# A change to a kernel

A Trainium2 kernel in raw Bass. Each change is traced through the code before it is run; then its result is given, and at the end why.

## The inputs

From the reference program:

~~~python
kernel_name = 'mk_xattn_ffn_d1_seqx_r4_45e52d'
~~~

The reference program's inputs, by name, type and shape:

~~~text
x: float32 [16, 112, 1024]
ctx_4096: float32 [16, 375, 1024]
L0_xattn_wq: float32 [1024, 1024]
L0_xattn_wk: float32 [256, 1024]
L0_xattn_wv: float32 [256, 1024]
L0_xattn_wo: float32 [1024, 1024]
L0_xattn_ln_w: float32 [1024]
L0_ffn_weight: float32 [1024, 1024]
L0_ffn_bias: float32 [1024]
L0_ffn_gate_w: float32 [8, 1024]
L0_ffn_in_channel_scale: float32 [8, 1024]
L0_ffn_out_channel_scale: float32 [8, 1024]
~~~

## The kernel

This version passes the check below. Parts that the changes do not touch are left out, as marked.

~~~python
from contextlib import ExitStack
import numpy as np
import concourse.bass as bass
from concourse import mybir
F32 = mybir.dt.float32
F32R = mybir.dt.float32r
ALU = mybir.AluOpType
ACT = mybir.ActivationFunctionType
AX = mybir.AxisListType.X
P = 128
B, Q, D = 16, 112, 1024
K, KP = 375, 376
NH, NG, HD = 32, 8, 32
REP = NH // NG
NC = D // P
KC = 3
KCS = K // KC
# ... lines 18 to 21 left out
NE = 8
EPS = 1e-5
SCALE = float(HD) ** -0.5
VW = 2 * HD + 2
TT = 128
NT = T // TT
HALF = D // 2
NDB = B - 2
EROWS = 72
def f(ap):
    return ap.bitcast(F32)
def ctx_view(spare):
    return spare[:, 0:NC * KP].rearrange("p (c k) -> p c k", c=NC)
def phase_queries(nc, x, wq_t, ln_w, wkv_t, ctx_t, q_scr, ident, kv_hi, kv_lo, spare, c_in):
    with ExitStack() as ctx:
        sb = lambda n, s, d=F32: ctx.enter_context(nc.sbuf_tensor(n, s, d))
        sem = lambda n: ctx.enter_context(nc.semaphore(n))
        w_raw = sb("q_w_raw", [P, 2, D])
        raw = [w_raw[:, 0, :], w_raw[:, 1, :], spare[:, 0:D], spare[:, D:2 * D]]
# ... lines 41 to 44 left out
        x_n = sb("q_x_n", [Q, 2, D])
        stats = sb("q_stats", [Q, 2, 12])
        mv = sb("q_mv", [Q, 2, 2])
        rstd = sb("q_rstd", [Q, 2, 1])
# ... lines 49 to 54 left out
        xp = ctx.enter_context(nc.psum_tensor("q_xp", [P, 2, 512], F32))
# ... lines 56 to 64 left out
        xn_ready = sem("q_xn_ready")
        xp_ready = sem("q_xp_ready")
        xhi_ready = sem("q_xhi_ready")
        xlo_ready = sem("q_xlo_ready")
# ... lines 69 to 78 left out
        with nc.Block() as block:
# ... lines 80 to 130 left out
            def _(dve):
# ... lines 132 to 155 left out
                def split_x(b):
                    grp, t0 = b // GB, (b % GB) * Q
                    dve.wait_ge(xhi_ready, b + 1)
                    dst = xt_lo[grp % 2][:, :, t0:t0 + Q].rearrange("p (k c) t -> p k c t", k=2)
                    hi = f(xt_hi[grp % 2][:, :, t0:t0 + Q]).rearrange("p (k c) t -> p k c t", k=2)
                    src = xp[:, :, 0:4 * Q].rearrange("p k (c t) -> p k c t", c=4)
                    dve.tensor_tensor(dst, src, hi, ALU.subtract).then_inc(xlo_ready, 1)
# ... lines 163 to 191 left out
            def _(act):
                def split_w(i):
                    act.wait_ge(w_in[i % 4], 16 * (i // 4 + 1))
                    if i < NC:
                        act.activation(w_hi[:, i, :], raw[i % 4], ACT.Copy, scale=lnw[:, i:i + 1]).then_inc(whi_ready, 1)
                    else:
                        act.copy(kv_hi[:, kv_piece(i - NC), :],
                                 raw[i % 4].rearrange("p (c h) -> p c h", c=2)).then_inc(whi_ready, 1)
                def split_x(b):
                    grp, t0 = b // GB, (b % GB) * Q
                    act.wait_ge(xp_ready, b + 1)
                    if grp >= 2:
                        act.wait_ge(q_mm, NG * (grp - 1))
                    dst = xt_hi[grp % 2][:, :, t0:t0 + Q].rearrange("p (k c) t -> p k c t", k=2)
                    src = xp[:, :, 0:4 * Q].rearrange("p k (c t) -> p k c t", c=4)
                    act.copy(dst, src).then_inc(xhi_ready, 1)
# ... lines 208 to 212 left out
                for kind, i in steps():
                    if kind == "x":
                        split_x(i)
                    elif kind == "q":
# ... lines 217 to 219 left out
                        act.copy(q_hi[i % 4][:], qp[i % 4][:, 0:QG]).then_inc(qhi_ready, 1)
# ... lines 221 to 223 left out
            def _(pe):
                for kind, i in [("x", b) for b in range(GB)] + steps():
                    if kind == "x":
                        pe.wait_ge(xn_ready, i + 1)
                        if i >= 1:
                            pe.wait_ge(xlo_ready, i)
                        for c in range(NC):
                            mm = pe.transpose(xp[:, c // 4, (c % 4) * Q:(c % 4 + 1) * Q],
                                              x_n[:, i % 2, c * P:(c + 1) * P], ident[0:Q, 0:Q])
                        mm.then_inc(xp_ready, 1)
                    elif kind == "q":
                        grp, g = i // NG, i % NG
                        if g == 0:
                            pe.wait_ge(xlo_ready, GB * (grp + 1))
                        if i >= 4:
                            pe.wait_ge(qlo_ready, i - 3)
                        for c in range(NC):
# ... lines 241 to 247 left out
                            mm = pe.matmul(out, wl, xh, start=False, stop=(c == NC - 1))
                        mm.then_inc(q_mm, 1)
def tile_views(spare):
    return [spare[:, i * D:(i + 1) * D].rearrange("p (c t) -> p c t", c=NC) for i in range(3)]
def load_attention(sp, views, o_scr, r_scr, t0, at_in, reps=range(REP)):
    a, b, r1 = views
    for r in reps:
        rows = slice(HD * r, HD * r + HD)
        sp.dma_start(a[rows, :, :], o_scr[0:HD, :, r, bass.ds(t0, TT)]).then_inc(at_in, 16)
        sp.dma_start(b[rows, :, :], o_scr[HD:2 * HD, :, r, bass.ds(t0, TT)]).then_inc(at_in, 16)
        sp.dma_start(r1[rows, :, :], r_scr[:, :, r, bass.ds(t0, TT)].broadcast_to([HD, NC, TT])).then_inc(at_in, 16)
# ... lines 259 to 261 left out
def phase_attention(nc, ctx_t, q_scr, o_scr, ident, w_hi, w_lo, wo_raw, spare, c_in, wo_t, r_scr, w_in, at_in):
    with ExitStack() as ctx:
        sb = lambda n, s, d=F32: ctx.enter_context(nc.sbuf_tensor(n, s, d))
        ps = lambda n, s: ctx.enter_context(nc.psum_tensor(n, s, F32))
        sem = lambda n: ctx.enter_context(nc.semaphore(n))
# ... lines 267 to 299 left out
        neg_ready = sem("a_neg_ready")
# ... lines 301 to 310 left out
        den_in = sem("a_den_in")
        den_rec = sem("a_den_rec")
# ... lines 313 to 317 left out
        def schedule(eng, emit):
            for n in range(-3, PEEL):
                emit(n, n, n % 2, 0)
            with eng.Fori(PEEL // 2, PEEL // 2 + LOOPS) as j:
                emit(None, 2 * j, 0, j)
                emit(None, 2 * j + 1, 1, j)
            for n in range(PEEL + 2 * LOOPS, B):
                emit(n, n, n % 2, 0)
        def on(static, ahead):
            return static is None or 0 <= static + ahead < B
# ... lines 328 to 350 left out
        NDEN = NDB * Q // 4
        den = spare[:, 2 * D:2 * D + NDEN]
        o_tok = o_scr.rearrange("v g r b q -> v g r (b q)")
        with nc.Block() as block:
            @block.sync
            def _(sp):
                def prefetch(s, g):
# ... lines 358 to 360 left out
                    if s == B - 2 and g == 1:
                        for i in range(2):
                            sp.wait_ge(o_out[i], 16 * NDB * NG // 2)
                        sp.dma_start(den, denominators(o_tok, 2 * HD, 0, NDB)).then_inc(den_in, 16)
                    if s == B - 2 and g == 5:
                        sp.wait_ge(den_rec, 1)
                        sp.dma_start(denominators(r_scr, 0, 0, NDB), den).then_inc(r_out, 16)
# ... lines 368 to 391 left out
                def emit(s, n, par, j):
                    for g in range(NG):
                        if g >= 2 and on(s, 0):
                            sp.wait_ge(o_ready, NG * n + g - 1)
                            store_o(n, g - 2)
                        if g < 2 and on(s, -1):
                            sp.wait_ge(o_ready, NG * n + g - 1)
                            store_o(n - 1, NG - 2 + g)
                        if g == 0 and on(s, 1):
                            if on(s, -1):
                                sp.wait_ge(b_mm, NG * n)
                            load_q(n + 1, 1 - par, 1)
                            sp.wait_ge(k_lo_ready, 2 * (n + 1) + 2)
                            stack_k(1 - par, 1)
                        if g == 2 and on(s, 3) and s != -3:
                            sp.wait_ge(c_hi_ready, 4 * (n + 3))
                            sp.wait_ge(c_lo_ready, 4 * (n + 3))
                            sp.dma_start(c_raw, ctx_t[n + 3]).then_inc(c_in, 16)
                        if g == 1 and on(s, 0):
                            sp.wait_ge(t_ready, 2 * (n + 1))
                            shift(par, 1)
                        if g == 4 and on(s, 2):
                            if on(s, 0):
                                sp.wait_ge(b_mm, NG * n + 4)
                            load_q(n + 2, par, 0)
                            sp.wait_ge(k_lo_ready, 2 * (n + 2) + 1)
                            stack_k(par, 0)
                        if g == 6 and on(s, 1):
                            sp.wait_ge(t_ready, 2 * (n + 1) + 1)
                            shift(1 - par, 0)
                        prefetch(s, g)
                schedule(sp, emit)
# ... lines 424 to 429 left out
            def _(pe):
                def scores_rows(s, b, par, jj, g, p):
# ... lines 432 to 436 left out
                    elif g > 0:
                        pe.wait_ge(a_max, 2 * g + p - 1)
                    for i in range(2):
                        r = 2 * p + i
                        mm = pe.matmul(row_banks(s, p)[0:Q, i, 0:KP], q_st[par][0:96, g, r * Q:(r + 1) * Q],
                                       k_st[par][0:96, g, :], start=True, stop=True)
                    mm.then_inc(a_mm, 1)
                def scores_cols(s, b, par, g):
# ... lines 445 to 450 left out
                    for c in range(KC):
                        mm = pe.matmul(b_ps[0:KCS, c, 0:REP * Q], k_st[par][:, g, c * KCS:(c + 1) * KCS],
                                       q_st[par][:, g, :], start=True, stop=True)
                    mm.then_inc(b_mm, 1)
                def pv(s, b, par, g):
# ... lines 456 to 460 left out
                    for c in range(KC):
                        w = v_st[par][:, c, g, :]
                        pe.matmul(o_ps[0:VW, 0:REP * Q], w, p_hi[g % 2][:, c, :], start=(c == 0), stop=False)
                        mm = pe.matmul(o_ps[0:VW, 0:REP * Q], w, p_lo[g % 2][:, c, :], start=False, stop=(c == KC - 1))
                    mm.then_inc(pv_mm, 1)
                def max_turn(s, b, h, bank):
                    pe.wait_ge(neg_ready, 2 * b + h + 1)
                    pe.transpose(bank[0:32, 0:Q], neg_max[:, h, :], ident[0:Q, 0:Q]).then_inc(t_mm, 1)
                def v_part(s, n, par, job, part):
# ... lines 470 to 472 left out
                    if part == 0:
                        if job == 0 and s == 0:
                            pe.wait_ge(k_lo_ready, 2 * (n + 1) + 1)
                        elif job == 0 and s != -2:
# ... lines 477 to 481 left out
                        elif job == 2:
                            pe.wait_ge(t_ready, 2 * n + 2)
                    cpar = 0 if s == -2 else 1 - par
                    for st in range(8 * part, 8 * part + 8):
# ... lines 486 to 490 left out
                        mm = pe.matmul(v_bank(par, job)[0:KCS, 0:NG * HD], a, w, start=(st == 0), stop=(st == 23))
                    if part == 2:
                        mm.then_inc(v_mm, 1)
                def k_part(s, n, par, job, part):
                    if not on(s, 2):
                        return
                    if part == 0 and job == 0:
                        if on(s, 0):
                            pe.wait_ge(t_ready, 2 * n + 2)
                        elif s == -1:
# ... lines 501 to 506 left out
                    for st in range(8 * part, 8 * part + 8):
# ... lines 508 to 512 left out
                        mm = pe.matmul(k_bank(par, job)[:, 0:KP], w, a, start=(st == 0), stop=(st == 23))
                    if part == 2:
                        mm.then_inc(k_mm, 1)
# ... lines 516 to 520 left out
                def emit(s, n, par, j):
                    if s == -1:
                        pe.wait_ge(ones_ready, 4)
                    for g in range(NG):
                        if on(s, 1) and not on(s, 0):
                            scores_rows(None if s is None else s + 1, n + 1, 1 - par, pair(s, par, j, 1), g, 0)
                        if g == 1 and on(s, 0):
                            pe.wait_ge(k_lo_ready, 2 * (n + 2) if on(s, 1) else 2 * B)
                            pe.wait_ge(t_ready, 2 * n + 1)
                            max_turn(s, n, 1, ring[1 - par])
                        if g == 6 and on(s, 1):
                            pe.wait_ge(v_lo_ready, KC if s == -1 else KC * (n + 1) + 2)
                            max_turn(s, n + 1, 0, ring[par])
                        if on(s, 0):
                            scores_cols(s, n, par, g)
                            if on(s, 1) and g != 2:
                                scores_rows(None if s is None else s + 1, n + 1, 1 - par, pair(s, par, j, 1), g, 0)
                        if g >= 2 and on(s, 0):
                            pv(s, n, par, g - 2)
                        if g < 2 and on(s, -1):
                            pv(None if s is None else s - 1, n - 1, 1 - par, NG - 2 + g)
                        if on(s, 0) and on(s, 1) and g == 2:
                            scores_rows(None if s is None else s + 1, n + 1, 1 - par, pair(s, par, j, 1), g, 0)
                        kv_piece(s, n, par, 2 * g)
                        if on(s, 1):
                            scores_rows(None if s is None else s + 1, n + 1, 1 - par, pair(s, par, j, 1), g, 1)
                        kv_piece(s, n, par, 2 * g + 1)
                schedule(pe, emit)
# ... lines 549 to 551 left out
            def _(dve):
                for i in range(2):
                    dve.memset(f(v_st[i][:, :, :, 2 * HD:VW]), 1.0).then_inc(ones_ready, 1)
                def row_maxima(s, b, g, p):
                    dve.wait_ge(a_mm, 16 * b + 2 * g + p + 1)
                    dve.tensor_reduce(row_max[:, g // 4, (g % 4) * 4 + 2 * p:(g % 4) * 4 + 2 * p + 2],
                                      row_banks(s, p)[0:Q, 0:2, 0:K], AX, ALU.max).then_inc(a_max, 1)
                def negate(s, b, h):
# ... lines 560 to 562 left out
                    dve.tensor_scalar(neg_max[:, h, 0:16].bitcast(F32R), row_max[:, h, :], -1.0, None, ALU.mult).then_inc(neg_step, 1)
                    dve.wait_ge(neg_step, 2 * b + h + 1)
                    dve.scalar_tensor_tensor(out=neg_max[:, h, 16:32], in0=row_max[:, h, :], scalar=-1.0,
                                             in1=neg_max[:, h, 0:16], op0=ALU.mult, op1=ALU.subtract).then_inc(neg_ready, 1)
# ... lines 567 to 571 left out
                def split_p(s, b, g):
# ... lines 573 to 576 left out
                    if s == B - 1:
# ... lines 578 to 580 left out
                        dve.tensor_tensor(p_lo[g % 2][:], p_f[g % 2][:], f(p_hi[g % 2][:]), ALU.subtract).then_inc(p_lo_ready, 1)
                def split_v(s, n, par, job):
                    b = v_batch(s, n)
                    if b is not None:
# ... lines 585 to 587 left out
                        dve.tensor_tensor(v[:, job, :, HD:2 * HD], src, f(v[:, job, :, 0:HD]),
                                          ALU.subtract).then_inc(v_lo_ready, 1)
                def split_k(b, bank, job):
                    dve.wait_ge(k_hi_ready, 2 * b + job + 1)
                    dve.tensor_tensor(k_lo[:, job, :], bank[:, 0:KP], f(k_hi[:, job, :]),
                                      ALU.subtract).then_inc(k_lo_ready, 1)
                def split_ctx(b, par, h):
                    dve.wait_ge(c_hi_ready, 4 * b + h + 1)
                    cs = slice(2 * h, 2 * h + 2)
                    dve.tensor_tensor(c_lo[par][:, cs, :], c_raw[:, cs, :], f(c_hi[par][:, cs, :]), ALU.subtract).then_inc(c_lo_ready, 1)
                def emit(s, n, par, j):
                    for g in range(NG):
# ... lines 600 to 612 left out
                        if s == B - 2 and g == 4:
                            dve.wait_ge(den_in, 16)
                            dve.reciprocal(den, den).then_inc(den_rec, 1)
# ... lines 616 to 621 left out
                        if on(s, 1):
                            row_maxima(None if s is None else s + 1, n + 1, g, 1)
                            if g == 3:
                                negate(None if s is None else s + 1, n + 1, 0)
                            if g == 7:
                                negate(None if s is None else s + 1, n + 1, 1)
# ... lines 628 to 635 left out
                schedule(dve, emit)
            @block.gpsimd
            def _(pool):
                for i in range(2):
                    pool.memset(f(k_st[i][96:98, :, :]), 1.0).then_inc(ones_ready, 1)
                def emit(s, n, par, j):
                    for g in range(NG):
                        if on(s, 0) and s != B - 1:
                            pool.wait_ge(p_hi_ready, NG * n + g + 1)
                            pool.tensor_tensor(p_lo[g % 2][:], p_f[g % 2][:], f(p_hi[g % 2][:]), ALU.subtract).then_inc(p_lo_ready, 1)
                schedule(pool, emit)
            @block.scalar
            def _(act):
                def exponentials(s, b, g):
# ... lines 650 to 652 left out
                    act.activation(p_f[g % 2][:], b_ps[0:KCS, :, 0:REP * Q], ACT.Exp, scale=SCALE).then_inc(exp_ready, 1)
                def take_o(s, b, g):
# ... lines 655 to 657 left out
                    act.copy(o_sb[g % 2][:], o_ps[0:VW, 0:REP * Q]).then_inc(o_ready, 1)
                def take_v(s, n, par, job):
                    b = v_batch(s, n)
                    if b is not None:
# ... lines 662 to 665 left out
                        act.copy(v_st[0 if s == -2 else 1 - par][:, job, :, 0:HD], src).then_inc(v_hi_ready, 1)
                def take_k(s, b, par, jj, job):
# ... lines 668 to 670 left out
                    act.copy(k_hi[:, job, :], k_bank(par, job)[:, 0:KP]).then_inc(k_hi_ready, 1)
                def split_ctx(s, b, par, h):
# ... lines 673 to 676 left out
                    act.copy(c_hi[par][:, cs, :], c_raw[:, cs, :]).then_inc(c_hi_ready, 1)
                def emit(s, n, par, j):
                    ahead = lambda k: None if s is None else s + k
                    for g in range(NG):
                        if on(s, 0):
                            exponentials(s, n, g)
                        if g >= 2 and on(s, 0):
                            take_o(s, n, g - 2)
                        if g < 2 and on(s, -1):
                            take_o(ahead(-1), n - 1, NG - 2 + g)
                        if g in (1, 4, 6):
                            take_v(s, n, par, (1, 4, 6).index(g))
                        if g in (3, 7) and on(s, 2):
                            take_k(ahead(2), n + 2, par, pair(s, par, j, 3), (3, 7).index(g))
                        for q, k in ctx_splits(s, g):
                            split_ctx(ahead(k), n + k, (par + k) % 2, q)
                schedule(act, emit)
                take_o(B - 1, B - 1, NG - 2)
                take_o(B - 1, B - 1, NG - 1)
def phase_output(nc, x, wf_t, bias, gate_t, in_scale, out_scale, o_scr, r_scr, out, ident, wo_raw, spare,
                 w_in, at_in):
    with ExitStack() as ctx:
        sb = lambda n, s, d=F32: ctx.enter_context(nc.sbuf_tensor(n, s, d))
        ps = lambda n, s: ctx.enter_context(nc.psum_tensor(n, s, F32))
        sem = lambda n: ctx.enter_context(nc.semaphore(n))
        two = range(2)
        wo_hi = sb("o_wo_hi", [P, NC, D], F32R)
# ... lines 704 to 709 stand in the diff
        a_first, b_t, r_t = tile_views(spare)
        a_t = [a_first, sb("o_a_t1", [P, NC, TT])]
        den = sb("o_den_last", [P, (B - NDB) * Q // 4])
        a_hi = [sb(f"o_a_hi{i}", [P, NC, TT], F32R) for i in two]
        a_lo = [sb(f"o_a_lo{i}", [P, NC, TT], F32R) for i in two]
        x_in = [sb(f"o_x_in{i}", [TT, D]) for i in two]
# ... lines 716 to 734 stand in the diff
        rden = sb("o_rden", [TT, 1])
        route = sb("o_route", [TT, EROWS])
        route_t = sb("o_route_t", [EROWS, TT], F32R)
        w_ps = ps("o_w_ps", [P, 2, HALF])
        x_ps = ps("o_x_ps", [P, 2, HALF])
        f_ps = ps("o_f_ps", [P, 2, HALF])
        o_ps = ps("o_o_ps", [P, HALF])
# ... lines 742 to 748 stand in the diff
        scales_in = [sem(f"o_scales_in{i}") for i in two]
        xin = [sem(f"o_xin{i}") for i in two]
        out_done = sem("o_out_done")
        wf_v = wf_t.rearrange("(c p) h -> c p h", p=P)
        PEEL, LOOPS = 3, 5
        def schedule(eng, emit, first=-1):
            for n in range(first, PEEL):
                emit(n, n, n % 2)
            with eng.Fori(PEEL // 2, PEEL // 2 + LOOPS) as j:
                emit(None, 2 * j + 1, 1)
                emit(None, 2 * j + 2, 0)
            for n in range(PEEL + 2 * LOOPS, NT + 2):
                emit(n, n, n % 2)
        def on(static, ahead):
            return static is None or 0 <= static + ahead < NT
        def past(static, ahead, least):
            return static is None or static + ahead >= least
        def slot(static, n, par, ahead):
            return (static + ahead) // 2 if static is not None else None
        chunks = lambda ap: ap.rearrange("p k (c t) -> p (k c) t", c=NC // 2)
        with nc.Block() as block:
            @block.sync
            def _(sp):
                sp.dma_start(gate[:], gate_t).then_inc(S["small_in"], 16)
                sp.dma_start(bias_b[:], bias.rearrange("(a d) -> a d", a=1).broadcast_to([P, D])).then_inc(S["small_in"], 16)
                def load_wf(c):
                    sp.wait_ge(S["w_lo_ready"], c + 1)
                    sp.dma_start(raw[c], wf_v[c]).then_inc(w_in[c], 16)
                def load_scales(i, src):
                    if i == 0:
                        sp.wait_ge(S["zero_ready"], 1)
                    else:
                        sp.wait_ge(S["scale_ready"], 1)
                    for r in range(3):
                        sp.dma_start(s_raw[32 * r:32 * r + NE, :], src).then_inc(scales_in[i], 16)
                def emit(s, n, par):
                    if on(s, 1):
                        if past(s, 0, 0):
                            sp.wait_ge(S["at_ready"], n + 1)
                            sp.sem_inc(S["waited_sp"], 1)
                        if past(s, -1, 0):
                            sp.wait_ge(S["alo_ready"], n)
                        t0 = (n + 1) * TT
                        if s != -1:
                            load_attention(sp, (a_t[1 - par], b_t, r_t), o_scr, r_scr, t0, at_in)
                        if past(s, -1, 0):
                            sp.wait_ge(S["x1_ready"], 2 * n)
# ... lines 796 to 812 stand in the diff
                pool.wait_ge(S["small_in"], 2 * 16)
                def emit(s, n, par):
                    if on(s, 1) and s != -1:
                        pool.wait_ge(S["ahi_ready"], n + 2)
                        if past(s, 0, 1):
                            pool.wait_ge(S["w_mm"], 2 * n)
                        pool.tensor_tensor(a_lo[1 - par][:], a_t[1 - par][:], f(a_hi[1 - par][:]),
                                           ALU.subtract).then_inc(S["alo_ready"], 1)
                    if on(s, 0):
                        pool.wait_ge(S["var_ready"], n + 1)
                        pool.tensor_tensor(rstd[:], var[:], half_pow[:], ALU.pow).then_inc(S["rstd_ready"], 1)
                    if on(s, -2):
# ... lines 825 to 839 stand in the diff
                schedule(pool, emit)
                pool.wait_ge(out_done, 16 * NT)
            @block.tensor
            def _(pe):
                def wo_chunk(par, c, h):
                    hs = slice(HALF * h, HALF * (h + 1))
                    pe.matmul(w_ps[:, h, :], a_hi[par][:, c, :], wo_hi[:, c, hs], start=(c == 0), stop=False)
                    pe.matmul(w_ps[:, h, :], a_hi[par][:, c, :], wo_lo[:, c, hs], start=False, stop=False)
                    return pe.matmul(w_ps[:, h, :], a_lo[par][:, c, :], wo_hi[:, c, hs], start=False, stop=(c == NC - 1))
                def wo(s, n, par, h, between=None):
                    if h == 0:
                        pe.wait_ge(S["alo_ready"], n + 1)
                    if past(s, 0, 1):
                        pe.wait_ge(S["x1_ready"], 2 * n - 1 + h)
                    for c in range(NC):
                        if c == NC // 2 and between:
                            between()
                        mm = wo_chunk(par, c, h)
                    mm.then_inc(S["w_mm"], 1)
                def wo_first():
                    pe.wait_ge(S["alo_ready"], 1)
                    for c in range(NC):
                        pe.wait_ge(S["w_lo_ready"], c + 1)
                        for h in range(2):
                            mm = wo_chunk(0, c, h)
                            if c == NC - 1:
                                mm.then_inc(S["w_mm"], 1)
                def turn_routes(s, m):
                    pe.wait_ge(S["route_ready"], m + 1)
                    pe.transpose(s_ps[0:EROWS, 0:TT], route[:], ident[:]).then_inc(S["rt_mm"], 1)
# ... lines 870 to 875 stand in the diff
                    mm.then_inc(S["is_mm"], 1)
                def scale_out(s, m, h):
                    if not (h == 0 and s is not None and s == 2):
                        pe.wait_ge(S["osc_ready"], 2 * m + h)
                    pe.matmul(o_ps[:], route_t[:], s_out[:, HALF * h:HALF * (h + 1)], start=True, stop=True).then_inc(S["os_mm"], 1)
                def turn_x(s, m):
                    pe.wait_ge(S["xn_ready"], m + 1)
                    if s is None or s >= 2:
                        pe.wait_ge(S["xs_ready"], m)
                    for c in range(NC):
# ... lines 886 to 896 stand in the diff
                        pe.wait_ge(S["xslo_ready"], m + 1)
                    if s is None or s > 2:
                        pe.wait_ge(S["y_ready"], 2 * m - 1 + h)
                    hs = slice(HALF * h, HALF * (h + 1))
                    for c in range(NC):
                        if c == NC // 2 and between:
                            between()
                        if s == 2 and h == 0:
                            pe.wait_ge(S["sign_ready"], c + 1)
                        pe.matmul(f_ps[:, h, :], xs_hi[:, c, :], sign[:, c, hs], start=(c == 0), stop=False)
                        mm = pe.matmul(f_ps[:, h, :], xs_lo[:, c, :], sign[:, c, hs], start=False, stop=(c == NC - 1))
                    mm.then_inc(S["f_mm"], 1)
# ... lines 909 to 915 stand in the diff
                    if s == 0:
                        wo_first()
                    elif on(s, 0):
                        wo(s, n, par, 0, routes)
                    elif routes:
                        routes()
                    if on(s, -2):
                        if s == 2:
                            pe.wait_ge(S["scale_ready"], 2)
                        scale_in(s, n - 2)
                        scale_out(s, n - 2, 0)
                    if on(s, 0) and s != 0:
                        wo(s, n, par, 1)
                    if on(s, -1):
                        turn_x(s, n - 1)
                    if on(s, -2):
                        scale_out(s, n - 2, 1)
                        ffn(s, n - 2, 0)
                    if on(s, -1):
                        logits(s, n - 1, 1 - par)
                    if on(s, -2):
                        ffn(s, n - 2, 1, turned)
                    elif turned:
                        turned()
                pe.wait_ge(S["small_in"], 2 * 16)
                schedule(pe, emit)
            @block.scalar
            def _(act):
                def signs(half):
                    for c in range(4 * half, 4 * half + 4):
                        act.wait_ge(w_in[c], 32)
                        act.activation(sign[:, c, :], raw[c], ACT.Sign).then_inc(S["sign_ready"], 1)
                def emit(s, n, par):
                    if on(s, 1):
                        act.wait_ge(S["at_ready"], n + 2)
                        if past(s, 0, 1):
                            act.wait_ge(S["w_mm"], 2 * n)
                            act.wait_ge(S["alo_ready"], n)
                        act.copy(a_hi[1 - par][:], a_t[1 - par][:]).then_inc(S["ahi_ready"], 1)
                    if s == 1:
                        act.wait_ge(S["sign_ready"], NC)
                    if on(s, -2):
                        act.wait_ge(S["os_mm"], 2 * (n - 2) + 1)
                        if past(s, -2, 1):
                            act.wait_ge(S["y_ready"], 2 * (n - 2))
                        act.copy(osc[:, 0:HALF], o_ps[:]).then_inc(S["osc_ready"], 1)
                        act.wait_ge(S["xs_ready"], n - 1)
                        if past(s, -2, 1):
                            act.wait_ge(S["f_mm"], 2 * (n - 2))
# ... lines 965 to 985 stand in the diff
                signs(0)
                act.wait_ge(scales_in[1], 3 * 16)
                act.copy(s_out[:], s_raw).then_inc(S["scale_hi"], 1)
                signs(1)
                schedule(act, emit, 1)
            @block.vector
            def _(dve):
                def split_scales(i):
                    st = (s_in, s_out)[i]
                    dve.wait_ge(S["scale_hi"], i + 1)
                    dve.tensor_tensor(st[64:EROWS, :], s_raw[64:EROWS, :], f(st[64:EROWS, :]), ALU.subtract).then_inc(S["scale_ready"], 1)
                def combine(s, m, par):
                    dve.wait_ge(at_in, 3 * REP * 16 * (m + 1))
                    dve.tensor_tensor(a_t[par][:], a_t[par][:], b_t[:], ALU.add).then_inc(S["sum_ready"], 1)
                def normalise_a(s, m, par):
                    dve.wait_ge(S["sum_ready"], m + 1)
                    dve.tensor_tensor(a_t[par][:], a_t[par][:], r_t[:], ALU.mult).then_inc(S["at_ready"], 1)
                def add_x(s, m, par, jj, h):
                    hs = slice(HALF * h, HALF * (h + 1))
                    dve.wait_ge(S["w_mm"], 2 * m + h + 1)
                    if h == 0:
# ... lines 1007 to 1010 left out
                        if past(s, 0, 2):
                            dve.wait_ge(S["x1b_ready"], m - 1)
                    dve.tensor_tensor(x1[par][:, hs], w_ps[:, h, :], x_in[par][:, hs], ALU.add).then_inc(S["x1_ready"], 1)
                def normalise(s, m, par):
                    if past(s, 0, 1):
                        dve.wait_ge(S["xt_mm"], m)
                    for h in range(2):
                        dve.wait_ge(S["x1_ready"], 2 * m + h + 1)
                        dve.bn_stats(stats[:, 6 * h:6 * h + 6], x1[par][:, HALF * h:HALF * (h + 1)]).then_inc(S["stat_step"], 1)
                    dve.wait_ge(S["stat_step"], 3 * m + 2)
                    dve.sem_inc(S["waited_dve"], 1)
# ... lines 1022 to 1029 stand in the diff
                        dve.wait_ge(S["sign_ready"], NC)
                    if past(s, -2, 1):
                        dve.wait_ge(S["xslo_ready"], m)
                    dve.tensor_tensor(xs[:], chunks(x_ps[:]), x_t[par][:], ALU.mult).then_inc(S["xs_ready"], 1)
                    dve.wait_ge(S["xshi_ready"], m + 1)
                    dve.tensor_tensor(xs_lo[:], xs[:], f(xs_hi[:]), ALU.subtract).then_inc(S["xslo_ready"], 1)
                def scale_y(s, m, h):
# ... lines 1037 to 1048 stand in the diff
                    for k in (0, 64):
                        dve.tensor_scalar(route[:, k:k + NE].bitcast(F32R), ex[:], rden[:], None, ALU.mult).then_inc(S["route_hi"], 1)
                    dve.wait_ge(S["route_hi"], 2 * m + 2)
                    dve.scalar_tensor_tensor(out=route[:, 32:32 + NE], in0=ex[:], scalar=rden[:],
                                             in1=route[:, 0:NE], op0=ALU.mult, op1=ALU.subtract).then_inc(S["route_ready"], 1)
                def emit(s, n, par):
                    if on(s, 1):
                        combine(s, n + 1, 1 - par)
                    if on(s, -2):
                        dve.wait_ge(S["rt_mm"], n - 1)
                        dve.tensor_copy(route_t[:], s_ps[0:EROWS, 0:TT]).then_inc(S["rt_ready"], 1)
                    if on(s, 1):
                        normalise_a(s, n + 1, 1 - par)
                    if on(s, 0):
                        jj = None if s is not None else (8 * n + 16 if par == 0 else 8 * n + 8)
                        add_x(s, n, par, jj, 0)
                    if on(s, -2):
                        scale_x(s, n - 2, par)
# ... lines 1067 to 1072 stand in the diff
                        routing(s, n - 1)
                    if on(s, -2):
                        scale_y(s, n - 2, 1)
                emit(-1, -1, 1)
                dve.memset(half_pow[:], -0.5).then_inc(S["const_ready"], 1)
                dve.memset(route[:], 0.0).then_inc(S["const_ready"], 1)
                for c in range(NC):
                    dve.wait_ge(S["w_hi_ready"], c + 1)
                    dve.tensor_tensor(wo_lo[:, c, :], raw[c], f(wo_hi[:, c, :]), ALU.subtract).then_inc(S["w_lo_ready"], 1)
                    if c == 0:
                        dve.wait_ge(S["ahi_ready"], 1)
# ... lines 1084 to 1092 stand in the diff
def build(nc, x, ctx_t, wq_t, wkv_t, wo_t, ln_w, wf_t, bias, gate_t, in_scale, out_scale, out):
    q_scr = nc.dram_tensor("q_scratch", (2, HD, B, NG, REP, Q), F32).ap()
    o_scr = nc.dram_tensor("o_scratch", (VW, NG, REP, B, Q), F32).ap()
    r_scr = nc.dram_tensor("r_scratch", (1, NG, REP, T), F32).ap()
    with ExitStack() as ctx:
        ident = ctx.enter_context(nc.sbuf_tensor("ident", [P, P], F32))
        zeroed = ctx.enter_context(nc.semaphore("ident_zeroed"))
        with nc.Block() as block:
            @block.gpsimd
            def _(pool):
                pool.memset(ident[:], 0.0).then_inc(zeroed, 1)
                pool.wait_ge(zeroed, 1)
                pool.affine_select(out=ident[:], in_=ident[:], compare_op=ALU.not_equal, fill=1.0, base=0,
# ... lines 1106 to 1110 left out
        wo_raw = nc.alloc_sbuf_tensor_at("wo_raw", [P, NC, D], F32, offset=kv_at)
        spare = ctx.enter_context(nc.sbuf_tensor("spare", [P, 3 * D], F32))
# ... lines 1113 to 1115 left out
        phase_queries(nc, x, wq_t, ln_w, wkv_t, ctx_t, q_scr, ident, kv_hi, kv_lo, spare, c_in)
        phase_attention(nc, ctx_t, q_scr, o_scr, ident, kv_hi, kv_lo, wo_raw, spare, c_in, wo_t, r_scr, w_in, at_in)
        phase_output(nc, x.rearrange("b q d -> (b q) d"), wf_t, bias, gate_t, in_scale, out_scale,
                     o_scr.rearrange("v g r b q -> v g r (b q)"), r_scr, out, ident, wo_raw, spare, w_in, at_in)
def kernel(x, ctx_4096, L0_xattn_wq, L0_xattn_wk, L0_xattn_wv, L0_xattn_wo, L0_xattn_ln_w, L0_ffn_weight,
# ... lines 1121 to 1127 left out
    arrays = {
# ... lines 1129 to 1135 left out
        "bias": lay(L0_ffn_bias),
        "gate_t": lay(np.asarray(L0_ffn_gate_w).T.reshape(NC, P, NE).transpose(1, 0, 2)),
        "in_scale": lay(L0_ffn_in_channel_scale),
        "out_scale": lay(L0_ffn_out_channel_scale),
# ... lines 1140 to 1143 left out
    out = nc.dram_tensor("out", (T, D), F32, kind="ExternalOutput").ap()
    build(nc, *args, out)
    got = run_bass_kernel_spmd(nc, [{f"in_{n}": a for n, a in arrays.items()}], core_ids=[0])
    return got.results[0]["out"].reshape(B, Q, D)
~~~

## The check

Each version is built for the chip and then run in the instruction-level simulator with its race detector on. The run must end, and the outputs must be finite and agree with the reference within bounds. A version can fail by a data race, a semaphore race, a deadlock, NaN or inf, wrong values, a read of memory that it has not written, or a refusal by the build. The simulator fills memory that was never written with NaN and refuses most reads of bytes that still belong to an earlier tile.

## Change 1, to the kernel above

~~~diff
--- before.py
+++ after.py
@@ -704,6 +704,7 @@
         wo_lo = sb("o_wo_lo", [P, NC, D], F32R)
         sign = sb("o_sign", [P, NC, D], F32R)
         gate = sb("o_gate", [P, NC, NE])
+        gate_hl = sb("o_gate_hl", [P, NC, 2 * NE], F32R)
         s_in = sb("o_s_in", [EROWS, D], F32R)
         s_out = sb("o_s_out", [EROWS, D], F32R)
         bias_b = sb("o_bias", [P, D])
@@ -716,19 +717,22 @@
         x1 = [sb(f"o_x1{i}", [TT, D]) for i in two]
         s_raw = x1[1][0:EROWS, :]
         raw = [wo_raw[:, c, :] for c in range(NC)]
-        x1b = raw[0:2]
-        x_n = sb("o_x_n", [TT, D])
+        x1b = raw[1:3]
+        x_n = raw[0]
+        x_hi = sb("o_x_hi", [P, NC, TT], F32R)
+        x_lo = sb("o_x_lo", [P, NC, TT], F32R)
         x_t = [raw[i].rearrange("p (c t) -> p c t", c=NC) for i in (5, 6)]
         xs = raw[4].rearrange("p (c t) -> p c t", c=NC)
         xs_hi = sb("o_xs_hi", [P, NC, TT], F32R)
         xs_lo = sb("o_xs_lo", [P, NC, TT], F32R)
-        osc, y, y_out = raw[7], raw[2], raw[3]
+        osc, y = raw[7], raw[3]
         stats = sb("o_stats", [TT, 12])
         mv = sb("o_mv", [TT, 2])
         var = sb("o_var", [TT, 1])
         rstd = sb("o_rstd", [TT, 1])
         half_pow = sb("o_half_pow", [TT, 1])
-        lg_t = sb("o_lg_t", [NE, TT])
+        lg_t = sb("o_lg_t", [2 * NE, TT])
+        lg = sb("o_lg", [TT, NE])
         neg = sb("o_neg", [TT, 1])
         ex = sb("o_ex", [TT, NE])
         esum = sb("o_esum", [TT, 1])
@@ -742,7 +746,7 @@
         s_ps = ps("o_s_ps", [P, HALF])
         names = """w_hi_ready w_lo_ready neg_w_ready sign_ready small_in zero_ready scale_hi scale_ready
             sum_ready den_in den_rec r_out at_ready ahi_ready alo_ready w_mm x1_ready stat_step var_ready rstd_ready
-            xn_ready x1b_ready xt_mm xt_ready lg_mm lg_ready lt_mm neg_ready ex_ready rden_ready route_hi
+            xn_ready x1b_ready gate_hi gate_ready xt_mm xhi_ready xlo_ready xt_ready lgsum_ready lg_mm lg_ready lt_mm neg_ready ex_ready rden_ready route_hi
             route_ready rt_mm rt_ready is_mm xs_ready xshi_ready xslo_ready os_mm osc_ready f_mm y_ready
             yout_ready const_ready waited_sp waited_pe waited_dve""".split()
         S = {k: sem("o_" + k) for k in names}
@@ -796,17 +800,18 @@
                         sp.dma_start(x_in[1 - par][:], x[bass.ds(t0, TT), :]).then_inc(xin[1 - par], 16)
                 emit(-1, -1, 1)
                 sp.dma_start(den[:], denominators(o_scr, 2 * HD, NDB, B)).then_inc(S["den_in"], 16)
+                emit(0, 0, 0)
                 load_scales(0, in_scale)
-                emit(0, 0, 0)
                 for c in range(NC):
                     load_wf(c)
-                    if c == 5:
-                        load_scales(1, out_scale)
-                    if c == 7:
+                    if c == 4:
                         sp.wait_ge(S["den_rec"], 1)
                         sp.dma_start(denominators(r_scr, 0, NDB, B), den[:]).then_inc(S["r_out"], 16)
+                    if c == 6:
+                        load_scales(1, out_scale)
+                emit(1, 1, 1)
                 sp.wait_ge(S["r_out"], 16)
-                schedule(sp, emit, 1)
+                schedule(sp, emit, 2)
             @block.gpsimd
             def _(pool):
                 pool.wait_ge(S["const_ready"], 1)
@@ -825,15 +830,13 @@
                         for h in range(2):
                             hs = slice(HALF * h, HALF * (h + 1))
                             pool.wait_ge(S["y_ready"], 2 * (n - 2) + h + 1)
-                            if h == 0 and past(s, -2, 1):
-                                pool.wait_ge(out_done, 16 * (n - 2))
-                            pool.tensor_tensor(y_out[:, hs], y[:, hs], x1b[par][:, hs], ALU.add).then_inc(S["yout_ready"], 1)
+                            pool.tensor_tensor(y[:, hs], y[:, hs], x1b[par][:, hs], ALU.add).then_inc(S["yout_ready"], 1)
                         pool.wait_ge(S["yout_ready"], 2 * (n - 1))
-                        pool.dma_start(out[bass.ds((n - 2) * TT, TT), :], y_out[:]).then_inc(out_done, 16)
+                        pool.dma_start(out[bass.ds((n - 2) * TT, TT), :], y).then_inc(out_done, 16)
                     if on(s, 0):
                         pool.wait_ge(S["x1_ready"], 2 * n + 2)
                         if s == 0:
-                            pool.wait_ge(S["sign_ready"], 2)
+                            pool.wait_ge(S["sign_ready"], 3)
                         if past(s, 0, 2):
                             pool.wait_ge(S["yout_ready"], 2 * (n - 1))
                         pool.tensor_tensor(x1b[par][:], x1[par][:], bias_b[:], ALU.add).then_inc(S["x1b_ready"], 1)
@@ -870,6 +873,7 @@
                 def scale_in(s, m):
                     pe.wait_ge(S["rt_ready"], m + 1)
                     pe.wait_ge(S["xt_ready"], m + 1)
+                    pe.wait_ge(S["xlo_ready"], m + 1)
                     for c in range(NC):
                         mm = pe.matmul(x_ps[:, c // 4, (c % 4) * TT:(c % 4 + 1) * TT], s_in[:, c * P:(c + 1) * P],
                                        route_t[:], start=True, stop=True)
@@ -886,11 +890,14 @@
                         mm = pe.transpose(x_ps[:, c // 4, (c % 4) * TT:(c % 4 + 1) * TT], x_n[:, c * P:(c + 1) * P], ident[:])
                     mm.then_inc(S["xt_mm"], 1)
                 def logits(s, m, par):
-                    pe.wait_ge(S["xt_ready"], m + 1)
+                    pe.wait_ge(S["xlo_ready"], m + 1)
+                    if s == 1:
+                        pe.wait_ge(S["gate_ready"], 1)
                     if s is None or s >= 2:
                         pe.wait_ge(S["rt_ready"], m)
                     for c in range(NC):
-                        mm = pe.matmul(s_ps[0:NE, 0:TT], gate[:, c, :], x_t[par][:, c, :], start=(c == 0), stop=(c == NC - 1))
+                        pe.matmul(s_ps[0:2 * NE, 0:TT], gate_hl[:, c, :], x_hi[:, c, :], start=(c == 0), stop=False)
+                        mm = pe.matmul(s_ps[0:2 * NE, 0:TT], gate_hl[:, c, :], x_lo[:, c, :], start=False, stop=(c == NC - 1))
                     mm.then_inc(S["lg_mm"], 1)
                 def ffn(s, m, h, between=None):
                     if h == 0:
@@ -909,7 +916,7 @@
                 def turn_logits(s, m):
                     pe.wait_ge(S["lg_ready"], m + 1)
                     pe.sem_inc(S["waited_pe"], 1)
-                    pe.transpose(s_ps[0:TT, 0:NE], lg_t[:], ident[0:NE, 0:NE]).then_inc(S["lt_mm"], 1)
+                    pe.transpose(s_ps[0:TT, 0:2 * NE], lg_t[:], ident[0:2 * NE, 0:2 * NE]).then_inc(S["lt_mm"], 1)
                 def emit(s, n, par):
                     routes = (lambda: turn_routes(s, n - 2)) if on(s, -2) else None
                     turned = (lambda: turn_logits(s, n - 1)) if on(s, -1) else None
@@ -965,21 +972,27 @@
                         act.copy(xs_hi[:], xs[:]).then_inc(S["xshi_ready"], 1)
                     if on(s, -1):
                         act.wait_ge(S["xt_mm"], n)
+                        if past(s, -1, 1):
+                            act.wait_ge(S["lg_mm"], n - 1)
+                        act.copy(x_hi[:], chunks(x_ps[:])).then_inc(S["xhi_ready"], 1)
                         act.copy(x_t[1 - par][:], chunks(x_ps[:])).then_inc(S["xt_ready"], 1)
                     if on(s, -2):
                         act.wait_ge(S["os_mm"], 2 * (n - 2) + 2)
                         act.copy(osc[:, HALF:D], o_ps[:]).then_inc(S["osc_ready"], 1)
                     if on(s, -1):
                         act.wait_ge(S["lg_mm"], n)
-                        act.copy(lg_t[:], s_ps[0:NE, 0:TT]).then_inc(S["lg_ready"], 1)
+                        act.copy(lg_t[:], s_ps[0:2 * NE, 0:TT]).then_inc(S["lg_ready"], 1)
                         act.wait_ge(S["neg_ready"], n)
-                        act.activation(ex[:], s_ps[0:TT, 0:NE], ACT.Exp, bias=neg[:], accum_out=esum[:]).then_inc(S["ex_ready"], 1)
+                        act.activation(ex[:], lg[:], ACT.Exp, bias=neg[:], accum_out=esum[:]).then_inc(S["ex_ready"], 1)
                 for c in range(NC):
                     act.wait_ge(w_in[c], 16)
                     act.copy(wo_hi[:, c, :], raw[c]).then_inc(S["w_hi_ready"], 1)
                     if c == 1:
                         emit(-1, -1, 1)
-                    if c == 4:
+                    if c == 3:
+                        act.wait_ge(S["small_in"], 2 * 16)
+                        act.copy(gate_hl[:, :, 0:NE], gate[:]).then_inc(S["gate_hi"], 1)
+                    if c == 5:
                         act.wait_ge(scales_in[0], 3 * 16)
                         act.copy(s_in[:], s_raw).then_inc(S["scale_hi"], 1)
                 emit(0, 0, 0)
@@ -1022,8 +1035,15 @@
                     dve.bn_aggr(mv[:], stats[:]).then_inc(S["stat_step"], 1)
                     dve.wait_ge(S["stat_step"], 3 * m + 3)
                     dve.tensor_scalar(var[:], mv[:, 1:2], 1.0, EPS, ALU.mult, ALU.add).then_inc(S["var_ready"], 1)
+                    if on(s, -1):
+                        split_x(m - 1)
                     dve.wait_ge(S["rstd_ready"], m + 1)
-                    dve.tensor_scalar(x_n[:], x1[par][:], mv[:, 0:1], rstd[:], ALU.subtract, ALU.mult).then_inc(S["xn_ready"], 1)
+                    if s == 0:
+                        dve.wait_ge(S["sign_ready"], 1)
+                    dve.tensor_scalar(x_n, x1[par][:], mv[:, 0:1], rstd[:], ALU.subtract, ALU.mult).then_inc(S["xn_ready"], 1)
+                def split_x(m):
+                    dve.wait_ge(S["xhi_ready"], m + 1)
+                    dve.tensor_tensor(x_lo[:], chunks(x_ps[:]), f(x_hi[:]), ALU.subtract).then_inc(S["xlo_ready"], 1)
                 def scale_x(s, m, par):
                     dve.wait_ge(S["is_mm"], m + 1)
                     if s == 2:
@@ -1037,12 +1057,17 @@
                     hs = slice(HALF * h, HALF * (h + 1))
                     dve.wait_ge(S["f_mm"], 2 * m + h + 1)
                     dve.wait_ge(S["osc_ready"], 2 * m + h + 1)
-                    if past(s, -2, 1):
-                        dve.wait_ge(S["yout_ready"], 2 * m - 1 + h)
+                    if h == 0 and past(s, -2, 1):
+                        dve.wait_ge(out_done, 16 * m)
                     dve.tensor_tensor(y[:, hs], f_ps[:, h, :], osc[:, hs], ALU.mult).then_inc(S["y_ready"], 1)
                 def routing(s, m):
                     dve.wait_ge(S["lt_mm"], m + 1)
-                    dve.tensor_reduce(neg[:], s_ps[0:TT, 0:NE], AX, ALU.max, negate=True).then_inc(S["neg_ready"], 1)
+                    if past(s, -1, 1):
+                        dve.wait_ge(S["ex_ready"], m)
+                    dve.tensor_reduce(lg[:], s_ps[0:TT, 0:2 * NE].rearrange("t (k e) -> t e k", k=2), AX,
+                                      ALU.add).then_inc(S["lgsum_ready"], 1)
+                    dve.wait_ge(S["lgsum_ready"], m + 1)
+                    dve.tensor_reduce(neg[:], lg[:], AX, ALU.max, negate=True).then_inc(S["neg_ready"], 1)
                     dve.wait_ge(S["ex_ready"], m + 1)
                     dve.reciprocal(rden[:], esum[:]).then_inc(S["rden_ready"], 1)
                     dve.wait_ge(S["rden_ready"], m + 1)
@@ -1067,6 +1092,8 @@
                     if on(s, 0):
                         add_x(s, n, par, jj, 1)
                         normalise(s, n, par)
+                    elif on(s, -1):
+                        split_x(n - 1)
                     if on(s, -2):
                         scale_y(s, n - 2, 0)
                     if on(s, -1):
@@ -1084,9 +1111,13 @@
                         dve.tensor_tensor(a_lo[0][:], a_t[0], f(a_hi[0][:]), ALU.subtract).then_inc(S["alo_ready"], 1)
                         dve.memset(s_raw, 0.0).then_inc(S["zero_ready"], 1)
                     if c == 4:
+                        dve.wait_ge(S["den_in"], 16)
+                        dve.reciprocal(den[:], den[:]).then_inc(S["den_rec"], 1)
+                        dve.wait_ge(S["gate_hi"], 1)
+                        dve.tensor_tensor(gate_hl[:, :, NE:2 * NE], gate[:], f(gate_hl[:, :, 0:NE]),
+                                          ALU.subtract).then_inc(S["gate_ready"], 1)
+                    if c == 5:
                         split_scales(0)
-                dve.wait_ge(S["den_in"], 16)
-                dve.reciprocal(den[:], den[:]).then_inc(S["den_rec"], 1)
                 emit(0, 0, 0)
                 split_scales(1)
                 schedule(dve, emit, 1)
~~~

### Trace

1. Inventory, in diff order.
- SBUF: adds `gate_hl`, `x_hi`, `x_lo`, `lg`; `lg_t` grows to 16 rows; `x_n` moves to `raw[0]`, `x1b` to `raw[1:3]`, `y` to `raw[3]`; `y_out` goes.
- Semaphores: `gate_hi`, `gate_ready`, `xhi_ready`, `xlo_ready`, `lgsum_ready`.
- SP: `emit(0,0,0)` precedes `load_scales(0)`; the den store moves to c==4, `load_scales(1)` to c==6; `emit(1,1,1)` precedes the `r_out` wait.
- Pool: in-place add on `y`; its `out_done` wait goes; `sign_ready` 2 becomes 3.
- PE: `scale_in` also waits `xlo_ready`; logits become two F32R matmuls into `s_ps[0:16]`; the transpose is 16 wide.
- ACT: `x_hi` copy, gate copy at c==3, scale copy at c==5, Exp from `lg`.
- DVE: `split_x`, `out_done` wait in `scale_y`, sum of halves, den and gate work at c==4, `split_scales(0)` at c==5.

2. Space, bytes per partition. Shared: ident 512, spare 12288, wo_raw 32768, together 45568. Output phase: three [8,1024] weights 98304; gate 256; gate_hl 512; s_in, s_out, bias 12288; a_t1 4096; den 224; a_hi and a_lo 16384; x_in 8192; x1 8192; x_hi and x_lo 8192; xs_hi and xs_lo 8192; lg_t and route_t 1024; route 288; small ones about 150. That is about 166290, in all about 211860. The Trainium skill's SBUF page leaves about 208 KiB. About 1000 remain, and padding the small tensors to 32 bytes costs some 200. Allocations in the left-out build lines cannot be added, so this fits on the printed lines with a thin margin.

3. Recycled `raw` rows. `x_n` overwrites `raw[0]`, read by `signs(0)` at c=0: DVE at s==0 waits `sign_ready` 1. `x1b` uses `raw[1]` and `raw[2]`: Pool waits 3 at s==0, which covers both. `y` in `raw[3]` is first written at s==2, after DVE waited `sign_ready` NC in `scale_x`. The WF loads into these rows precede the signs through `w_in[c]` 32. Every row has its wait.

4. Does the prologue deadlock? DVE c=0 waits `ahi_ready` 1, given by ACT after c=1, which needs no DVE split. SP `emit(0)` needs `at_ready` 1 from DVE `emit(-1)`. `load_scales(0)` needs `zero_ready`, DVE c=0. ACT c==3 needs `small_in` 32, issued first by SP. DVE c==4 needs `den_in`, issued before `emit(0)`, and `gate_hi` from ACT c==3. ACT c==5 gives `scale_hi` 1, DVE c==5 gives `scale_ready` 1. SP c==4 needs `w_lo_ready` 5 and `den_rec`; c==6 needs `scale_ready` 1, already due. ACT `emit(0)` needs `at_ready` 2, from DVE `emit(0)`, which reaches `normalise_a(1)` before its `sign_ready` wait. Then `signs(0)` runs. No cycle.

5. SP `emit(1)` before `r_out`: it reads `r_scr` tokens 256 to 383, while the pending store covers tokens from 14*112 = 1568. The ranges are disjoint. Its waits, `at_ready` 2, `alo_ready` 1 and `x1_ready` 2, come from DVE `emit(0)`, the c==0 split and `wo_first`. `schedule(sp, emit, 2)` then starts at 2, so no trip is doubled.

6. `split_x` in the loop. Trip n=1: PE does `wo(1,1)`, then `turn_x(0)`; ACT copies `x_hi`; DVE in `normalise(1)` has passed `xt_mm` 1 and waits `xhi_ready` 1, which ACT grants without needing DVE beyond `normalise_a(2)`. PE `logits(0)` waits `xlo_ready` 1. Middle n=6: `turn_x(5)` needs `xs_ready` 5, from `scale_x(4)` earlier in DVE's trip; ACT needs `lg_mm` 5 from PE's previous trip. n=14: `on(s,0)` is false, and `elif on(s,-1)` performs `split_x(13)`. n=15 does none. Counts reach 14.

7. Could `x_lo` be overwritten while PE reads it? `split_x(m)` waits `xhi_ready` m+1, whose copy waits `lg_mm` m, so the previous logits have finished. `x_ps` is rewritten by `scale_in` only after `xt_ready` and `xlo_ready` m+1, so both readers are done.

8. Two readers at once: ACT does the `x_hi` copy, increments `xhi_ready`, then reads `x_ps` again into `x_t`. DVE needs only `xhi_ready` before reading the same two banks. Nothing orders these two reads. The Trainium skill's PSUM page says different engines collide in one bank × quadrant even read against read, on silicon. The values themselves are stable, so an access-ordering detector that asks for a write sees nothing. Whether this simulator flags read against read is not shown by any line; it remains the main risk.

9. Single `y`: `scale_y(m,0)` waits `out_done` 16*m, so the previous store has read `y`; half 1 follows on the same engine after that wait. Store m cannot be issued until both halves of `y(m)` are written, so only one store is in flight and the count is unambiguous. Pool issues store m-1 in trip n-1, before its later work needs DVE's trip n. The in-place add waits `y_ready`, and the DMA waits `yout_ready` 2(n-1).

10. Logits. Columns 0:8 carry gate hi, 8:16 gate lo, each times x_hi + x_lo. After the transpose, `"t (k e) -> t e k"` summed over k gives the full logit in F32. One group with `start` at c=0 covers bank `s_ps`, and `rt_ready` m guards it. `lg` is overwritten only after `ex_ready` m; Exp waits `neg_ready`, which follows `lgsum_ready`. `s_ps` is next written by `turn_routes` after `route_ready`, after the sum read it. F32R operands are written by ACT and DVE into F32R tiles; DVE takes one PSUM input in `split_x`. All legal.

11. `x_t`: its old reader in logits is gone; `scale_x` reaches it through `is_mm`, after `xt_ready`. `gate_ready` is awaited at s==1 before the first logits.

12. Weighing: dependencies, counts and algebra close. The riskiest new access is DVE's read of `x_ps` beside ACT's `x_t` copy; its data are fixed until `scale_in`, which waits `xt_ready` and `xlo_ready`. Tight SBUF is second. A pass is the likelier result, with a bank conflict the leading alternative.

Verdict before the run: it passes the check (chance of passing: 66 in 100).

### Result

The version failed with a data race.

~~~text
PsumBankConflict: PSUM bank conflict (core 0): DVE READ(o_x_ps) and the earlier Activation READ(o_x_ps) both use PSUM bank 2, partitions 0-31, and nothing orders them: the earlier instruction is Activation instruction #484 and engine DVE is only synchronized with Activation instructions through #483.
Prior Instruction I-8172 : ACT TensorCopy out=[dt.float32@wo_raw_70_set+5120:[[8192, 128], [1, 1024]]] in=[dt.float32@o_x_ps_set:[[1024, 128], [1, 1024]]]  update:S[o_xt_ready]++1
Current Instruction I-8386 : DVE TensorTensor wait:S[o_xhi_ready]>=1 out=[dt.float32r@o_x_lo_set:[[1024, 128], [1, 1024]]] in=[dt.float32@o_x_ps_set:[[1024, 128], [1, 1024]], dt.float32@o_x_hi_set:[[1024, 128], [1, 1024]]] op=AluOpType.subtract  update:S[o_xlo_ready]++1
~~~

## Trying a fix

Step 8 found this fault: Activation #484 is the `x_t` copy of `o_x_ps`, while DVE's `split_x` waits only for `o_xhi_ready`, hence through #483. The new subtraction set it off. DVE must also wait for `xt_ready`; placing that in `split_x` covers both of its callers.

~~~diff
--- before.py
+++ after.py
@@ -1044,4 +1044,5 @@
                 def split_x(m):
                     dve.wait_ge(S["xhi_ready"], m + 1)
+                    dve.wait_ge(S["xt_ready"], m + 1)
                     dve.tensor_tensor(x_lo[:], chunks(x_ps[:]), f(x_hi[:]), ALU.subtract).then_inc(S["xlo_ready"], 1)
                 def scale_x(s, m, par):
~~~

`xt_ready` reaches m + 1 only when the `x_t` copy has finished, so both Activation reads of `x_ps` precede DVE's. That copy directly follows the `x_hi` copy and waits for nothing from DVE in between, so no cycle arises; the count is one per token tile, 14 in all. Space is unchanged. The remaining risk is a later fault in the logits or the single `y` buffer that the early stop hid, though their waits close on paper. Chance of passing: 86 in 100.

The patched version passed the check.

The run confirms that the `xt_ready` wait orders the two reads and that no second fault was hidden in the logits or the single `y`; the patched version was not run on a chip. It cures the fault and keeps the whole change. It gives up only the overlap of DVE's read with the `x_t` copy, which the bank rule forbids. The `xt_ready` wait in `scale_in` is now implied by `xlo_ready`.

## Why change 1 failed

The rule that decides the case comes from the message, and the Trainium skill's PSUM page agrees: two engines may not use one bank and quadrant at once, reads included. Stable bytes do not replace the order.

Before the change, DVE's read of `x_ps` in `scale_x` followed `is_mm`, which followed `xt_ready`.

A chip would likely be harmed (not run): the page measured ScalarE-read with VectorE-read raising `PSUM_COLLISION`, with colliding readers mostly getting wrong data.

The trace in hindsight. Step 8 found the pair and cited the page that says it collides, then discounted it: "The values themselves are stable, so an access-ordering detector that asks for a write sees nothing." It left open whether this detector flags reads, and the forecast took the favourable side. No printed line exempts reads, so the missing order should have decided the verdict before the run.

Step 12 repeated the error: "its data are fixed until `scale_in`" answers a stale-data question, not a bank question. Step 7's "both readers are done" holds only against PE's rewrite; it does not order the two readers against each other.

The recount holds elsewhere: 45568 + 166290 is 211858, about 1000 under the limit of about 212,800. The build accepted these allocations, and the patched version keeps them. The prologue order of step 4, the 1568 boundary of step 5 and the 14 splits of step 6 also stand.

To carry over. When a change adds an access to a PSUM tile from another engine, check that semaphores order it against every access of the first engine to the same bank and 32-partition quadrant, reads included. A wait on the first of two copies does not cover the second.
